# A change to a kernel

A Trainium2 kernel in raw Bass. Each change is traced through the code before it is run; then its result is given, and at the end why.

## The inputs

From the reference program:

~~~python
kernel_name = 'mk_xattn_ffn_d2_seqx_r8_8733a9'
~~~

The reference program's inputs, by name, type and shape:

~~~text
x: float32 [8, 128, 128]
ctx_1024: float32 [8, 128, 128]
L0_xattn_wqg: float32 [128]
L0_xattn_bqg: float32 [128]
L0_xattn_wkg: float32 [128]
L0_xattn_bkg: float32 [128]
L0_xattn_wvg: float32 [128]
L0_xattn_bvg: float32 [128]
L0_xattn_wql: float32 [128]
L0_xattn_bql: float32 [128]
L0_xattn_wkl: float32 [128]
L0_xattn_bkl: float32 [128]
L0_xattn_wvl: float32 [128]
L0_xattn_bvl: float32 [128]
L0_xattn_wp: float32 [128]
L0_xattn_bp: float32 [128]
L0_ffn_sim_matrix: float32 [128, 16]
L0_ffn_gates: float32 [16]
L0_ffn_q_proj: float32 [16, 128, 64]
L0_ffn_k_proj: float32 [16, 128, 64]
L0_ffn_v_proj: float32 [16, 128, 64]
L0_ffn_o_proj: float32 [16, 64, 128]
L1_xattn_Wk: float32 [128, 128]
L1_xattn_bk: float32 [128]
L1_xattn_Wq: float32 [128, 128]
L1_xattn_bq: float32 [128]
L1_xattn_Wc: float32 [128, 128]
L1_xattn_bc: float32 [128]
L1_ffn_Wg: float32 [128, 8]
L1_ffn_W1: float32 [8, 128, 176]
L1_ffn_W2: float32 [8, 128, 176]
L1_ffn_W3: float32 [8, 176, 128]
L1_ffn_Ws1: float32 [128, 352]
L1_ffn_Ws2: float32 [128, 352]
L1_ffn_Ws3: float32 [352, 128]
~~~

## The kernel

This version passes the check below. Parts that the changes do not touch are left out, as marked.

~~~python
import math
from contextlib import ExitStack
import concourse.bass as bass
from concourse import mybir
F32 = mybir.dt.float32
F32R = mybir.dt.float32r
BF16 = mybir.dt.bfloat16
I32 = mybir.dt.int32
ALU = mybir.AluOpType
ACT = mybir.ActivationFunctionType
AX = mybir.AxisListType
NB = 8
T = 128
C = 128
H0, D0 = 4, 32
E0, HD = 16, 64
H1, D1 = 16, 8
E1, HID = 8, 176
HS = 2 * HID
HALF = NB // 2
EPS = 1e-5
NEG = -1e30
RUP = HS + E1 * HID
NSHARED = HS // 128
NROUTED = E1 * HID // 128
NCH = NSHARED + NROUTED + 1
S0_SCALE = C ** -0.5
A_SCALE = HD ** -0.5
S1_SCALE = D1 ** -0.5
Q3 = 4 * NB + 3
NU = 2 * NB
F4 = Q3 + 23
LAST = F4 + 2 * NCH + 4
ON_POOL = 2 * NCH - 2
WQG, BQG, WQL, BQL, WVG, BVG, WVL, BVL, WP = range(9)
R_BP, R_BC, R_BK, R_BQ = range(4)
def bc(ap, axis, n):
    a = ap.unsqueeze(axis)
    shape = list(a.shape)
    shape[axis] = n
    return a.to_broadcast(shape)
def build(nc, x_d, ctx_d, ctxT_d, cols_d, rows_d, kv_d, wattn_d, wqkv_d, wo_d, wa_d, wb_d, wdn_d, wg_d, out_d):
    starts, ends = {}, {}
    with ExitStack() as ctx:
        def sb(name, shape, dt=F32):
            t = ctx.enter_context(nc.sbuf_tensor(name, shape, dt))
            ends[name] = nc.sbuf_base
            starts[name] = nc.sbuf_base - math.prod(shape[1:]) * mybir.dt.size(dt)
            return t
        def over(name, shape, dt, under, skip=0):
            at = starts[under] + skip
            assert at + math.prod(shape[1:]) * mybir.dt.size(dt) <= ends[under]
            return nc.alloc_sbuf_tensor_at(name, shape, dt, offset=at)
        def sem(name):
            return ctx.enter_context(nc.semaphore(name))
        xr = sb("xr", [T, NB, C])
# ... lines 57 to 64 left out
        wattn = sb("wattn", [C, 3, C])
# ... lines 66 to 71 left out
        ident = sb("ident", [128, 128])
# ... lines 73 to 85 left out
        st = sb("st", [128, 4, NB, 6])
# ... lines 87 to 141 left out
        yq = sb("yq", [T, H1, D1])
        yT = sb("yT", [C, 2, T])
        vT = exT[:, 0, :, :].rearrange("p a n -> p (a n)").rearrange("p (v n) -> p v n", v=2)
        bd = exT[:, 1, :, :].rearrange("p a n -> p (a n)").rearrange("p (f v i n) -> p f v i n", f=2, v=2, i=HALF)
# ... lines 146 to 161 left out
        psum = ctx.enter_context(nc.psum_tensor("psum", [128, 8, 512], F32))
        PB = [psum[:, i, :] for i in (0, 4, 1, 5, 2, 6, 7, 3)]
# ... lines 164 to 179 left out
        k1_used = sem("k1_used"); s_used = sem("s_used"); x1_ready = sem("x1_ready"); lg_used = sem("lg_used")
        x2_ready = sem("x2_ready"); klo_ready = sem("klo_ready"); khi_ready = sem("khi_ready"); x3_ready = sem("x3_ready"); xbc_ready = sem("xbc_ready")
        nmx_ready = sem("nmx_ready"); mixw_ready = sem("mixw_ready")
        k1_ready = sem("k1_ready"); sim2_ready = sem("sim2_ready"); simsum_ready = sem("simsum_ready")
        ssq_ready = sem("ssq_ready"); simr_ready = sem("simr_ready"); simn_ready = sem("simn_ready")
        egate_ready = sem("egate_ready"); vT_ready = sem("vT_ready")
        xn1_ready = sem("xn1_ready"); s_ready = sem("s_ready"); sc_ready = sem("sc_ready"); sce_ready = sem("sce_ready")
        bd_ready = sem("bd_ready"); att_ready = sem("att_ready")
        xn2_ready = sem("xn2_ready"); xn2T_ps = sem("xn2T_ps"); xn2T_ready = sem("xn2T_ready")
        lg_ps = sem("lg_ps"); gin_ready = sem("gin_ready"); gex_ready = sem("gex_ready")
        parts_ready = sem("parts_ready"); rwT_ps = sem("rwT_ps"); rwT_ready = sem("rwT_ready")
        rb_ready = sem("rb_ready"); hm_ready = sem("hm_ready"); qkv_done = sem("qkv_done")
        qk_ready = sem("qk_ready"); qkT_ps = sem("qkT_ps"); qkT_ready = sem("qkT_ready")
        s2_ps = sem("s2_ps"); s2_ready = sem("s2_ready"); p2_ready = sem("p2_ready"); pn_ready = sem("pn_ready")
        pT2_ps = sem("pT2_ps"); pT2_ready = sem("pT2_ready"); aT_ps = sem("aT_ps"); aT_ready = sem("aT_ready")
        mix_ready = sem("mix_ready"); o_ready = sem("o_ready")
        kp_ready = sem("kp_ready"); ksp_ready = sem("ksp_ready"); ksT_ps = sem("ksT_ps"); ks_ready = sem("ks_ready")
        xn3_ready = sem("xn3_ready"); xn3T_ps = sem("xn3T_ps"); xn3T_ready = sem("xn3T_ready")
        qp_ready = sem("qp_ready"); qsp_ready = sem("qsp_ready"); qsT_ps = sem("qsT_ps"); qs_ready = sem("qs_ready")
        vm_ready = sem("vm_ready")
        s3_ready = sem("s3_ready"); mx3_ready = sem("mx3_ready"); msp_ready = sem("msp_ready")
        mT_ps = sem("mT_ps"); mT_ready = sem("mT_ready"); sT_ready = sem("sT_ready"); ex_ready = sem("ex_ready")
        pv_done = sem("pv_done"); y_ready = sem("y_ready"); z_ps = sem("z_ps"); z_used = sem("z_used"); yT_ps = sem("yT_ps")
        yT_ready = sem("yT_ready"); c_ready = sem("c_ready")
        xn4_ready = sem("xn4_ready"); xn4T_ps = sem("xn4T_ps"); xn4T_ready = sem("xn4T_ready")
        rt_ps = sem("rt_ps"); rt_used = sem("rt_used"); rin_ready = sem("rin_ready"); rex_ready = sem("rex_ready")
        wparts_ready = sem("wparts_ready"); wT_ps = sem("wT_ps"); wT_ready = sem("wT_ready")
        up_ready = sem("up_ready"); gated_ready = sem("gated_ready"); prod_ready = sem("prod_ready")
        hid_ready = sem("hid_ready"); hhi_ready = sem("hhi_ready"); hlo_ready = sem("hlo_ready")
        x4hi_ready = sem("x4hi_ready"); x4lo_ready = sem("x4lo_ready")
        whi_ready = sem("whi_ready"); wlo_ready = sem("wlo_ready"); wdlo_ready = sem("wdlo_ready"); down_done = sem("down_done")
        out_ready = sem("out_ready"); stored = sem("stored")
        def bs(hf):
            return slice(HALF * hf, HALF * hf + HALF)
        def head_rows(h):
            return slice(D0 * h, D0 * h + D0)
        def chunk_rows(ch):
            return min(128, RUP - 128 * ch)
        def is_routed(k):
            return NSHARED <= k % NCH < NSHARED + NROUTED
        def n_routed(k):
            return NROUTED * (k // NCH) + min(max(k % NCH + 1 - NSHARED, 0), NROUTED)
        def routed_chunk(r):
            return (r - 1) // NROUTED * NCH + NSHARED + (r - 1) % NROUTED
        def tail(hf):
            return Q3 + 2 * (HALF * hf + HALF - 1) + 10
        def quarter(j):
            return slice(32 * j, 32 * j + 32)
        def score_bank(j):
            return 2 * (j % 2)
        def turned_score_bank(j):
            return 4 + 3 * (j % 2)
        def key_bank(hf):
            return 0 if hf else 5
        def turned_key_bank(b):
            return (6, 7, 7, 3, 7, 3, 7, 3)[b]
        def keys_of(hf):
            return slice(HALF * H1 * hf, HALF * H1 * hf + HALF * H1)
        def query_bank(b):
            return 7 if b < HALF else 6
        def router_bank(hf):
            return 5 if hf else 6
        def weights_in(hf):
            return tail(hf) + 9
        def b_read(eng, k):
            if is_routed(k):
                eng.wait_ge(prod_ready, n_routed(k))
            else:
                eng.wait_ge(hid_ready, k + 1)
        block = ctx.enter_context(nc.Block())
        @block.sync
        def _(sp):
            sp.dma_start(xr[:, bs(0), :], x_d[:, bs(0), :]).then_inc(ld_x[0], 16)
            sp.dma_start(cx[:, bs(0), :], ctx_d[:, bs(0), :]).then_inc(ld_ctx[0], 16)
            sp.dma_start(xr[:, bs(1), :], x_d[:, bs(1), :]).then_inc(ld_x[1], 16)
            sp.dma_start(cx[:, bs(1), :], ctx_d[:, bs(1), :]).then_inc(ld_ctx[1], 16)
            sp.dma_start(rowv[:, :], rows_d.partition_broadcast(128)).then_inc(ld_vec, 16)
            sp.dma_start(cxT[:, :], ctxT_d).then_inc(ld_ctxT, 16)
            sp.dma_start(wattn[:, :, :], wattn_d).then_inc(ld_attn, 16)
            sp.dma_start(wqkv[:, :, :], wqkv_d).then_inc(ld_qkv, 16)
            sp.dma_start(wo[:, :, :], wo_d).then_inc(ld_o, 16)
# ... lines 261 to 271 left out
        def _(pool):
            steps = [0]
            def link(ins):
                steps[0] += 1
                ins.then_inc(pool_step, 1)
                pool.wait_ge(pool_step, steps[0])
# ... lines 278 to 282 left out
            def power(dst, src, signal):
                nc.gpsimd.tensor_tensor(dst, src, m16[:, 0:src.shape[1]], ALU.pow).then_inc(signal, 1)
            def rstd_of(n, k, b0, b1):
                pool.wait_ge(ve_ready, n)
                power(rstd[:, k, b0:b1], ve[:, k, b0:b1], rstd_ready)
# ... lines 288 to 305 left out
            def fill_vm(b):
                if b >= 2:
                    pool.wait_ge(pv_done, b - 1)
                nc.gpsimd.tensor_copy(vm[:, b % 2, :, 0:D1], cx[:, b, :].rearrange("p (h i) -> p h i", i=D1)).then_inc(vm_ready, 1)
            def add_bc(b):
                pool.wait_ge(xn3_ready, b + 1)
                nc.gpsimd.tensor_tensor(xr[:, b, :], xr[:, b, :], rows[:, R_BC, :], ALU.add).then_inc(xbc_ready, 1)
            pool.wait_ge(ld_ctx[0], 16)
            pool.wait_ge(ld_ctx[1], 16)
# ... lines 315 to 319 left out
            def low_part(dst, src, hi):
                return nc.gpsimd.tensor_tensor(dst, src, hi.bitcast(F32), ALU.subtract)
            def split_x4(hf):
                cols4 = slice(512 * hf, 512 * hf + 512)
                pool.wait_ge(x4hi_ready, hf + 1)
                low_part(x4lo[:, cols4], xn4T[:, cols4], x4hi[:, cols4]).then_inc(x4lo_ready, 1)
            def split_up(ch):
                c = slice(128 * ch, 128 * ch + chunk_rows(ch))
                pool.wait_ge(whi_ready, ch + 1)
                low_part(walo[:, c], wa[:, c], wahi[:, c])
                low_part(wblo[:, c], wb[:, c], wbhi[:, c]).then_inc(wlo_ready, 1)
            def split_hidden(k):
                n = chunk_rows(k % NCH)
                pool.wait_ge(hhi_ready, k + 1)
                if k >= 3:
                    pool.wait_ge(down_done, k - 2)
                low_part(hlo[0:n, k % 3, :], hid[0:n, k % 2, :], hhi[0:n, k % 3, :]).then_inc(hlo_ready, 1)
# ... lines 337 to 350 left out
        def _(act):
# ... lines 352 to 356 left out
            def scaled_values(v, w, b):
                act.wait_ge(ld_ctxT, 16)
                nc.scalar.activation(vT[:, v, :], cxT[:, :], ACT.Identity, bias=cols[:, b:b + 1],
                                     scale=cols[:, w:w + 1]).then_inc(vT_ready, 1)
            def exp_channels(hf):
                act.wait_ge(sc_ready, hf + 1)
                nc.scalar.activation(sc2[:, hf, :, :, :], sc[:, hf, :, :, :], ACT.Exp, scale=S0_SCALE).then_inc(sce_ready, 1)
            def take_xn2T(hf):
                act.wait_ge(xn2T_ps, hf + 1)
                nc.scalar.activation(xn2T[:, bs(hf), :].rearrange("p b t -> p (b t)"), PB[6 + hf][:, :], ACT.Copy).then_inc(xn2T_ready, 1)
            def gate_exp(hf):
                act.wait_ge(gin_ready, hf + 1)
                nc.scalar.activation(gex[:, 0:HALF, :], gin[:, 0:HALF, :], ACT.Exp).then_inc(gex_ready, 1)
            def take_rwT(hf):
                act.wait_ge(rwT_ps, hf + 1)
                nc.scalar.activation(rwT[:, bs(hf), :].rearrange("p b t -> p (b t)"), PB[7 if hf else 2][:, 0:256].bitcast(BF16), ACT.Copy).then_inc(rwT_ready, 1)
            def high_keys(hf):
                act.wait_ge(kp_ready, hf + 1)
                nc.scalar.activation(ksp[:, keys_of(hf), 0:4:2, :].bitcast(F32R), bc(PB[key_bank(hf)][:, :].rearrange("p (h d) -> p h d", d=D1), 2, 2),
                                     ACT.Copy).then_inc(khi_ready, 1)
            def repeat_low_keys(hf):
                act.wait_ge(klo_ready, hf + 1)
                nc.scalar.activation(ksp[:, keys_of(hf), 3, :], ksp[:, keys_of(hf), 1, :], ACT.Copy).then_inc(ksp_ready, 1)
            def take_ks(b):
                act.wait_ge(ksT_ps, b + 1)
                nc.scalar.activation(ks[:, b, :, :].rearrange("p g t -> p (g t)"), PB[turned_key_bank(b)][:, :], ACT.Copy).then_inc(ks_ready, 1)
            scaled_values(0, WVG, BVG)
            exp_channels(0)
# ... lines 385 to 388 left out
            nc.scalar.activation(identb[:, :], ident[:, :], ACT.Copy)
            nc.scalar.activation(sel[:, :, :], bc(part16[:, :], 2, 128), ACT.Copy).then_inc(c_sel, 1)
            repeat_low_keys(0)
            take_ks(0)
# ... lines 393 to 402 left out
            def wide_marks():
                nc.scalar.activation(sel2[:, :, :, :].rearrange("p r j d -> p (r j) d"), bc(part16[:, :], 2, HD), ACT.Copy)
                nc.scalar.activation(selw[:, :, :], bc(part8[:, :], 2, HID), ACT.Copy).then_inc(c_sel, 1)
                nc.scalar.activation(sel4[:, :, :], bc(part4[:, :], 2, 128), ACT.Copy).then_inc(c_sel, 1)
            def take_qkv(b):
                act.wait_ge(qkv_done, 4 * b + 4)
                if b >= 2:
                    act.wait_ge(aT_ps, b - 1)
                bank = PB[0 if b % 2 == 0 else 2]
                nc.scalar.activation(qk[:, b % 2, :], bank[:, 0:2 * HD], ACT.Copy)
                nc.scalar.activation(v2[:, b % 2, :, :], bc(bank[:, 2 * HD:3 * HD], 1, 2), ACT.Copy).then_inc(qk_ready, 1)
            def take_qkT(b):
                act.wait_ge(qkT_ps, b + 1)
                if b >= 2:
                    act.wait_ge(s2_ps, b - 1)
                nc.scalar.activation(qkT[:, b % 2, :, :].rearrange("p a t -> p (a t)"), PB[1][0:HD, 0:2 * T], ACT.Copy).then_inc(qkT_ready, 1)
            def exp2(b):
                act.wait_ge(s2_ready, b + 1)
                act.wait_ge(nmx_ready, b + 1)
                if b >= 2:
                    act.wait_ge(pT2_ps, b - 1)
                nc.scalar.activation(pn[:, b % 2, :], s2[:, b % 2, :], ACT.Exp, bias=nmx2[:, b:b + 1], scale=A_SCALE,
                                     accum_out=den2[:, b:b + 1]).then_inc(p2_ready, 1)
            def take_pT(b):
                act.wait_ge(pT2_ps, b + 1)
                if b >= 2:
                    act.wait_ge(aT_ps, b - 1)
                nc.scalar.activation(pT2[:, b % 2, :], PB[3][:, 0:T], ACT.Copy).then_inc(pT2_ready, 1)
            def take_aT(b):
                act.wait_ge(aT_ps, b + 1)
                if b >= 2:
                    act.wait_ge(mix_ready, 2 * (b - 1))
                nc.scalar.activation(aT[:, b % 2, :], PB[3][:, 0:T], ACT.Copy).then_inc(aT_ready, 1)
            def take_xn3T(b):
                act.wait_ge(xn3T_ps, b + 1)
                if b >= 1:
                    act.wait_ge(qp_ready, b)
                nc.scalar.activation(xn3T[:, :], PB[query_bank(b)][:, 0:T], ACT.Copy).then_inc(xn3T_ready, 1)
            def take_qs(b):
                act.wait_ge(qsT_ps, b + 1)
                nc.scalar.activation(qs[:, b, :, :].rearrange("p g t -> p (g t)"), PB[query_bank(b)][:, :], ACT.Copy).then_inc(qs_ready, 1)
            def exp3(h):
                b, p = h // 2, h % 2
                act.wait_ge(sT_ready, h + 1)
                if b >= 2:
                    act.wait_ge(pv_done, b - 1)
                nc.scalar.activation(exT[:, b % 2, 2 * p:2 * p + 2, :], turned_pair, ACT.Exp).then_inc(ex_ready, 1)
            def take_mT(b):
                act.wait_ge(mT_ps, b + 1)
                if b >= 2:
                    act.wait_ge(sT_ready, 2 * (b - 1))
                nc.scalar.activation(mT[:, b % 2, :], PB[1][:, 0:T], ACT.Copy).then_inc(mT_ready, 1)
            def take_y(b):
                act.wait_ge(pv_done, b + 1)
                if b >= 1:
                    act.wait_ge(z_ps, b)
                nc.scalar.activation(ysb[:, :, :].rearrange("p g t -> p (g t)"), PB[3][:, :], ACT.Copy).then_inc(y_ready, 1)
            def take_yT(b):
                act.wait_ge(yT_ps, b + 1)
                if b >= 2:
                    act.wait_ge(c_ready, b - 1)
                nc.scalar.activation(yT[:, b % 2, :], PB[5][:, 0:T], ACT.Copy).then_inc(yT_ready, 1)
            def take_xn4T(hf):
                act.wait_ge(xn4T_ps, hf + 1)
                nc.scalar.activation(xn4T[:, 512 * hf:512 * hf + 512], PB[router_bank(hf)][:, :], ACT.Copy).then_inc(xn4T_ready, 1)
                act.wait_ge(xn4T_ready, hf + 1)
                nc.scalar.activation(x4hi[:, 512 * hf:512 * hf + 512], xn4T[:, 512 * hf:512 * hf + 512], ACT.Copy).then_inc(x4hi_ready, 1)
            def high_weights(ch):
                n = chunk_rows(ch)
                c = slice(128 * ch, 128 * ch + n)
                if ch == 0:
                    act.wait_ge(ld_up, 48)
                    act.wait_ge(ld_dn, 32)
                    act.wait_ge(ksT_ps, NB)
                    act.wait_ge(sT_ready, NU)
                nc.scalar.activation(wahi[:, c], wa[:, c], ACT.Copy)
                nc.scalar.activation(wbhi[:, c], wb[:, c], ACT.Copy)
                nc.scalar.activation(wdhi[0:n, ch, :], wdn[0:n, ch, :], ACT.Copy).then_inc(whi_ready, 1)
            def high_hidden(k):
                n = chunk_rows(k % NCH)
                act.wait_ge(hid_ready, k + 1)
                if k >= 3:
                    act.wait_ge(down_done, k - 2)
                nc.scalar.activation(hhi[0:n, k % 3, :], hid[0:n, k % 2, :], ACT.Copy).then_inc(hhi_ready, 1)
            def router_exp(hf):
                act.wait_ge(rin_ready, hf + 1)
                nc.scalar.activation(gex[:, 0:HALF, 0:E1], gin[:, 0:HALF, 0:E1], ACT.Exp).then_inc(rex_ready, 1)
            def take_wT(hf):
                act.wait_ge(wT_ps, hf + 1)
                nc.scalar.activation(wT[:, 512 * hf:512 * hf + 512], PB[router_bank(hf)][:, 0:256].bitcast(BF16), ACT.Copy).then_inc(wT_ready, 1)
            def silu(k):
                act.wait_ge(up_ready, k + 1)
                if k >= 2:
                    b_read(act, k - 2)
                n = chunk_rows(k % NCH)
                nc.scalar.activation(gated[0:n, k % 2, :], PB[0 if k % 2 == 0 else 2][0:n, :], ACT.Silu).then_inc(gated_ready, 1)
            def result(hf):
                act.wait_ge(down_done, NCH * (hf + 1))
                nc.scalar.activation(outT[:, hf, :], PB[5 if hf else 6][:, :], ACT.Copy).then_inc(out_ready, 1)
            for s in range(LAST):
                if s - F4 in (NCH + 3, 2 * NCH + 3):
# ... lines 504 to 516 left out
                        exp2(b)
                    if s == 4 * b + 9:
                        take_pT(b)
                    if s == 4 * b + 10:
                        take_aT(b)
                    if s == 4 * b + 16:
                        take_xn3T(b)
                    if s == 4 * b + 19:
                        take_qs(b)
                if s == 7:
                    gate_exp(1)
                if 0 <= s - Q3 - 3 < NU:
                    exp3(s - Q3 - 3)
                for b in range(NB):
                    if s == Q3 + 2 * b + 5:
                        take_y(b)
                    if s == Q3 + 2 * b + 7:
                        take_yT(b)
                    if s == Q3 + 2 * b + 2:
                        take_mT(b)
                for hf in range(2):
                    if s == tail(hf):
                        take_xn4T(hf)
                    if s == tail(hf) + 5:
                        router_exp(hf)
                    if s == weights_in(hf):
                        take_wT(hf)
                if 0 <= s - F4 + 3 < NCH:
                    high_weights(s - F4 + 3)
                if 0 <= s - F4 < 2 * NCH:
                    silu(s - F4)
                if 0 <= s - F4 - 1 < 2 * NCH:
                    high_hidden(s - F4 - 1)
        @block.vector
        def _(dve):
            steps = [0]
            def link(ins):
                steps[0] += 1
                ins.then_inc(dve_step, 1)
                dve.wait_ge(dve_step, steps[0])
            V = nc.vector
            def stats(k, b0, b1):
                for b in range(b0, b1):
                    ins = V.bn_stats(st[:, k, b, :], xr[:, b, :])
                link(ins)
                for b in range(b0, b1):
                    ins = V.bn_aggr(mv[:, k, b, :], st[:, k, b, :])
                link(ins)
                V.tensor_scalar(ve[:, k, b0:b1], mv[:, k, b0:b1, 1], EPS, None, ALU.add).then_inc(ve_ready, 1)
            def normalise(dst, k, b0, b1, n, signal):
                dve.wait_ge(rstd_ready, n)
                for b in range(b0, b1):
                    ins = V.tensor_scalar(dst[:, b, :], xr[:, b, :], mv[:, k, b, 0:1], rstd[:, k, b:b + 1],
                                          ALU.subtract, ALU.mult)
                ins.then_inc(signal, 1)
            def greatest(l, vi, e, n):
                link(V.tensor_reduce(gv[:, vi, 0:n], l, AX.X, ALU.max))
                link(V.tensor_tensor(ga[:, 0:n, 0:e], l, bc(gv[:, vi, 0:n], 2, e), ALU.is_equal))
            def earliest(f, vi, e, n):
                link(V.tensor_tensor(ga[:, 0:n, 0:e], ga[:, 0:n, 0:e], bc(order[:, E0 - e:E0], 1, n), ALU.mult))
                link(V.tensor_reduce(gv[:, vi, 0:n], ga[:, 0:n, 0:e], AX.X, ALU.max))
                link(V.tensor_tensor(f, ga[:, 0:n, 0:e], bc(gv[:, vi, 0:n], 2, e), ALU.is_equal))
            def two_best(e, n, step):
                l, a, b, rest = lg[:, 0:n, 0:e], f1[:, 0:n, 0:e], f2[:, 0:n, 0:e], rw[:, 0:n, 0:e]
# ... lines 581 to 584 left out
                if step == 2:
                    link(V.scalar_tensor_tensor(out=rest, in0=a, scalar=-1e30, in1=l, op0=ALU.mult, op1=ALU.add))
                    greatest(rest, 2, e, n)
                if step == 3:
                    earliest(b, 3, e, n)
                    link(V.tensor_tensor(a, a, b, ALU.add))
            def weigh(e, n, mask):
                p = rw[:, 0:n, 0:e]
                link(V.tensor_tensor(p, gex[:, 0:n, 0:e], mask, ALU.mult))
                link(V.tensor_reduce(gv[:, 4, 0:n], p, AX.X, ALU.add))
                link(V.reciprocal(gv[:, 5, 0:n], gv[:, 4, 0:n]))
                link(V.tensor_tensor(p, p, bc(gv[:, 5, 0:n], 2, e), ALU.mult))
            def three_parts(e, n, into, b0):
                p = rw[:, 0:n, 0:e]
                for j in range(3):
                    part = into[:, b0:b0 + n, j * e:j * e + e]
                    ins = V.tensor_copy(part, p)
                    if j < 2:
                        link(ins)
                        link(V.tensor_tensor(p, p, part, ALU.subtract))
                return ins
            def prepare():
                dve.wait_ge(ld_vec, 16 * 6)
                dve.wait_ge(c_ones, 1)
                V.tensor_scalar(wp2[:, :], cols[:, WP:WP + 1], 2.0, None, ALU.mult)
                V.tensor_scalar(rows[:, R_BQ, :], rows[:, R_BQ, :], S1_SCALE, None, ALU.mult)
                V.tensor_scalar(kb[:, 0, :], kv[:, 1, :], float(T), None, ALU.mult)
                V.tensor_scalar(kb[:, 1, :], kv[:, 3, :], float(T), None, ALU.mult)
                V.tensor_tensor(sim2[:, :], sim, sim, ALU.mult).then_inc(sim2_ready, 1)
            def marks():
                dve.wait_ge(c_id, 1)
                V.tensor_reduce(part16[:, :], ident[:, 0:3 * E0].rearrange("p (m e) -> p e m", m=3), AX.X, ALU.add)
                V.tensor_reduce(part8[:, :], ident[:, 0:3 * E1].rearrange("p (m e) -> p e m", m=3), AX.X, ALU.add)
                V.tensor_reduce(part4[:, :], ident[:, :].rearrange("p (j a g) -> p g j a", j=4, a=8)[:, :, :, 0:2], AX.XY, ALU.add).then_inc(c_part, 1)
            def sim_norm():
                dve.wait_ge(simsum_ready, 1)
                V.tensor_scalar(sim2[:, :], PB[7][:, 0:E0], 1e-24, None, ALU.max).then_inc(ssq_ready, 1)
            def gate_levels():
                dve.wait_ge(egate_ready, 1)
                link(V.tensor_scalar(sgate[:, :], sgate[:, :], 1.0, None, ALU.add))
                V.reciprocal(sgate[:, :], sgate[:, :])
# ... lines 626 to 659 left out
            def low_keys(hf):
                dve.wait_ge(khi_ready, hf + 1)
                V.tensor_tensor(ksp[:, keys_of(hf), 1, :], PB[key_bank(hf)][:, :].rearrange("p (h d) -> p h d", d=D1),
                                ksp[:, keys_of(hf), 0, :], ALU.subtract).then_inc(klo_ready, 1)
            def channel_softmax(hf):
                w = sc[:, hf, :, :, :].rearrange("p v i e -> p (v i) e")
                e = sc2[:, hf, :, :, :].rearrange("p v i e -> p (v i) e")
                dve.wait_ge(zeroed, 1)
                dve.wait_ge(sce_ready, hf + 1)
                link(V.tensor_reduce(cs[:, hf, :], e, AX.X, ALU.add))
                link(V.reciprocal(cs[:, hf, :], cs[:, hf, :]))
                link(V.scalar_tensor_tensor(out=w, in0=e, scalar=wp2[:, 0:1], in1=bc(cs[:, hf, :], 2, D0), op0=ALU.mult, op1=ALU.mult))
            def turn_heads(hf):
                w = sc[:, hf, :, :, :].rearrange("p v i e -> p (v i) e")
                for h in range(H0):
                    r = head_rows(h)
                    ins = V.transpose(bd[r, hf, :, :, r].rearrange("p v i e -> p (v i) e"), w[r, :, :])
                ins.then_inc(bd_ready, 1)
            def after_channels(hf):
                dve.wait_ge(att_ready, hf + 1)
                x = xr[:, bs(hf), :].rearrange("p b c -> p (b c)")
                V.tensor_tensor(x, x, PB[4 + hf][:, :], ALU.add).then_inc(x1_ready, 1)
                dve.wait_ge(x1_ready, hf + 1)
                stats(1, HALF * hf, HALF * hf + HALF)
            def norms(hf):
                n = hn[:, bs(hf)]
                link(V.tensor_tensor(n, rstd[:, 1, bs(hf)], rstd[:, 1, bs(hf)], ALU.mult))
                link(V.scalar_tensor_tensor(out=n, in0=n, scalar=float(C), in1=mv[:, 1, bs(hf), 1], op0=ALU.mult, op1=ALU.mult))
                V.tensor_scalar(n, n, 1e-24, None, ALU.max).then_inc(hn_ready, 1)
# ... lines 689 to 742 left out
            def scale_hidden(i):
                b, q = i // 4, i % 4
                dve.wait_ge(rb_ready, i + 1)
                if i >= 8:
                    dve.wait_ge(qkv_done, i - 7)
                V.tensor_tensor(hm[:, b % 2, 4 * q:4 * q + 4, :], bc(xn2T[:, b, :], 1, 4),
                                PB[4 if i % 2 == 0 else 6][:, :].rearrange("p (e t) -> p e t", e=4), ALU.mult).then_inc(hm_ready, 1)
            def split(src, dst, hi, lo):
                s4 = bc(src[:, :].rearrange("p (h d) -> p h d", d=D1), 2, 2)
                link(V.tensor_copy(dst[:, :, hi, :].bitcast(F32R), s4))
                return V.tensor_tensor(dst[:, :, lo, :], s4, dst[:, :, hi, :], ALU.subtract)
            def split_q(b):
                dve.wait_ge(qp_ready, b + 1)
                if b >= 1:
                    dve.wait_ge(qsT_ps, b)
                link(V.scalar_tensor_tensor(out=qf[:, :], in0=PB[query_bank(b)][:, 0:C], scalar=S1_SCALE, in1=rows[:, R_BQ, :],
                                            op0=ALU.mult, op1=ALU.add))
                split(qf, qsp, slice(0, 2), slice(2, 4)).then_inc(qsp_ready, 1)
            def softmax2_max(b):
                dve.wait_ge(s2_ps, b + 1)
                V.tensor_tensor_reduce(s2[:, b % 2, :], PB[1][:, 0:T], causal[:, :], 1.0, NEG, ALU.add, ALU.max,
                                       mx2[:, b:b + 1]).then_inc(s2_ready, 1)
                dve.wait_ge(s2_ready, b + 1)
                V.tensor_scalar(nmx2[:, b:b + 1], mx2[:, b:b + 1], -A_SCALE, None, ALU.mult).then_inc(nmx_ready, 1)
            def softmax2_norm(b):
                dve.wait_ge(p2_ready, b + 1)
                link(V.reciprocal(rden2[:, b:b + 1], den2[:, b:b + 1]))
                V.tensor_scalar(pn[:, b % 2, :], pn[:, b % 2, :], rden2[:, b:b + 1], None, ALU.mult).then_inc(pn_ready, 1)
            def mix(b, i):
                dve.wait_ge(mixw_ready, 2 * b + i + 1)
                dve.wait_ge(aT_ready, b + 1)
                if b >= 1:
                    dve.wait_ge(o_ready, b)
                V.tensor_tensor(mixT[:, 4 * i:4 * i + 4, :], bc(aT[:, b % 2, :], 1, 4),
                                PB[5][:, :].rearrange("p (r t) -> p r t", r=4), ALU.mult).then_inc(mix_ready, 1)
            def after_mixture(b):
                dve.wait_ge(o_ready, b + 1)
                V.tensor_tensor(xr[:, b, :], xr[:, b, :], PB[5][:, 0:C], ALU.add).then_inc(x2_ready, 1)
                dve.wait_ge(x2_ready, b + 1)
                stats(2, b, b + 1)
            def softmax3(h):
                b, p = h // 2, h % 2
                dve.wait_ge(s3_ready, h + 1)
                if b >= 2:
                    dve.wait_ge(msp_ready, b - 1)
                V.tensor_reduce(negm[:, b % 2, 2 * p:2 * p + 2, :], score_pair.rearrange("p j (g k) -> p j g k", g=4),
                                AX.X, ALU.max, negate=True).then_inc(mx3_ready, 1)
            def split_m(b):
                if b == 0:
                    dve.wait_ge(zeroed, 4)
                else:
                    dve.wait_ge(mT_ps, b)
                dve.wait_ge(mx3_ready, 2 * b + 2)
                link(V.tensor_copy(msp[:, :, 0:4].bitcast(F32R), negm[:, b % 2, :, :]))
                V.tensor_tensor(msp[:, :, 4:8], negm[:, b % 2, :, :], msp[:, :, 0:4], ALU.subtract).then_inc(msp_ready, 1)
            def divide(b):
                dve.wait_ge(z_ps, b + 1)
                bank = PB[3][:, :].rearrange("p (h c) -> p h c", c=32)
                link(V.reciprocal(ry[:, :], bank[:, :, D1]))
                if b >= 1:
                    dve.wait_ge(yT_ps, b)
                V.tensor_tensor(yq[:, :, :], bank[:, :, 0:D1], bc(ry[:, :], 2, D1), ALU.mult).then_inc(z_used, 1)
            def after_attention(b):
                dve.wait_ge(c_ready, b + 1)
                dve.wait_ge(xbc_ready, b + 1)
                V.tensor_tensor(xr[:, b, :], xr[:, b, :], PB[5][:, 0:C], ALU.add).then_inc(x3_ready, 1)
                dve.wait_ge(x3_ready, b + 1)
                stats(3, b, b + 1)
            def route(hf, step):
                if step == 0:
                    dve.wait_ge(rt_ps, hf + 1)
                    V.tensor_copy(lg[:, 0:HALF, 0:E1], PB[router_bank(hf)][:, 0:HALF * E1].rearrange("p (b e) -> p b e", e=E1)).then_inc(rt_used, 1)
                    dve.wait_ge(rt_used, hf + 1)
                two_best(E1, HALF, step)
                if step == 3:
                    V.tensor_tensor(gin[:, 0:HALF, 0:E1], lg[:, 0:HALF, 0:E1], bc(gv[:, 0, 0:HALF], 2, E1), ALU.subtract).then_inc(rin_ready, 1)
            def route_weights(hf, step):
                if step == 0:
                    dve.wait_ge(rex_ready, hf + 1)
                    weigh(E1, HALF, f1[:, 0:HALF, 0:E1])
                if step == 1:
                    dve.wait_ge(zeroed, 3)
                    three_parts(E1, HALF, wparts, HALF * hf).then_inc(wparts_ready, 1)
            def hidden(k):
                ch = k % NCH
                n = chunk_rows(ch)
# ... lines 829 to 838 left out
            def low_down(ch):
                n = chunk_rows(ch)
                dve.wait_ge(whi_ready, ch + 1)
                V.tensor_tensor(wdlo[0:n, ch, :], wdn[0:n, ch, :], wdhi[0:n, ch, :].bitcast(F32), ALU.subtract).then_inc(wdlo_ready, 1)
            def low_hidden(k):
                n = chunk_rows(k % NCH)
                dve.wait_ge(hhi_ready, k + 1)
                dve.wait_ge(down_done, k - 2)
                dve.wait_ge(hlo_ready, k)
                V.tensor_tensor(hlo[0:n, k % 3, :], hid[0:n, k % 2, :], hhi[0:n, k % 3, :].bitcast(F32), ALU.subtract).then_inc(hlo_ready, 1)
# ... lines 849 to 851 left out
            for s in range(LAST):
# ... lines 853 to 873 left out
                    after_channels(1)
                if s == 3:
                    normalise(xnb, 1, HALF, NB, 4, xn2_ready)
                    norms(1)
                if s == 6:
                    gate(1, 0)
                if 6 <= s < 12:
                    gate(1, s - 5)
                if 0 <= s - Q3 < NU:
                    softmax3(s - Q3)
                for b in range(NB):
                    if s == Q3 + 2 * b + 1:
                        split_m(b)
                    if s == Q3 + 2 * b + 6:
                        divide(b)
                    if s == Q3 + 2 * b + 8:
                        after_attention(b)
                    if s == Q3 + 2 * b + 9:
                        normalise(xnb, 3, b, b + 1, 5 + NB + b, xn4_ready)
                for hf in range(2):
                    if 0 <= s - tail(hf) - 1 < 4:
                        route(hf, s - tail(hf) - 1)
                    if 0 <= s - tail(hf) - 6 < 2:
                        route_weights(hf, s - tail(hf) - 6)
                if 0 <= s - F4 < 2 * NCH:
                    hidden(s - F4)
                if 0 <= s - F4 + 2 < NCH:
                    low_down(s - F4 + 2)
                if ON_POOL <= s - F4 - 1 < 2 * NCH:
                    low_hidden(s - F4 - 1)
        @block.tensor
        def _(pe):
            mm = nc.tensor.matmul
            tr = nc.tensor.transpose
            pe.wait_ge(c_ones, 1)
            def sum_keys(hf):
                pe.wait_ge(ld_ctx[hf], 16)
                for i in range(HALF):
                    b = HALF * hf + i
                    for h in range(H0):
                        r = head_rows(h)
                        last = mm(PB[1 + 2 * hf][r, D0 * i:D0 * i + D0], ones[:, 0:D0], cx[:, b, r], start=True, stop=True)
                last.then_inc(k1_ready, 1)
            def sum_queries(hf):
                pe.wait_ge(xn1_ready, hf + 1)
                for i in range(HALF):
                    b = HALF * hf + i
                    for h in range(H0):
                        r = head_rows(h)
                        mm(PB[2 * hf][r, D0 * i:D0 * i + D0], xna[:, b, r], cx[:, b, r], start=True, stop=True)
                        last = mm(PB[2 * hf][r, HALF * D0 + i:HALF * D0 + i + 1], xna[:, b, r], ones[:, 0:1], start=True, stop=True)
                last.then_inc(s_ready, 1)
            def add_rows(bank, r):
                pe.wait_ge(ld_vec, 16 * 6)
                pe.wait_ge(c_id, 1)
                mm(bank[:, :], ident[:, :], bc(rows[:, r, :], 1, HALF), start=True, stop=False)
            def project_keys(hf):
                if hf == 1:
# ... lines 932 to 935 left out
                for i in range(HALF):
                    b = HALF * hf + i
                    last = mm(PB[key_bank(hf)][:, C * i:C * i + C], cxT[:, T * b:T * b + T], wattn[:, 0, :], start=False, stop=(i == HALF - 1))
                last.then_inc(kp_ready, 1)
            def turn_keys(b):
# ... lines 941 to 949 left out
                for g in range(4):
                    heads = ksp[:, H1 * b + 4 * g:H1 * b + 4 * g + 4, :, :].rearrange("p j a d -> p (j a d)")
                    last = tr(PB[turned_key_bank(b)][:, T * g:T * g + T], heads, ident[:, :])
                last.then_inc(ksT_ps, 1)
            def attend_channels(hf):
                pe.wait_ge(bd_ready, hf + 1)
                for i in range(HALF):
                    b = HALF * hf + i
                    for v in range(2):
                        last = mm(PB[4 + hf][:, C * i:C * i + C], vT[:, v, T * b:T * b + T], bd[:, hf, v, i, :],
                                  start=False, stop=(v == 1 and i == HALF - 1))
                last.then_inc(att_ready, 1)
            def turn_x2(hf):
                pe.wait_ge(ks_ready, 7 if hf else 1)
                pe.wait_ge(xn2_ready, hf + 1)
                for i in range(HALF):
                    last = tr(PB[6 + hf][:, T * i:T * i + T], xnb[:, HALF * hf + i, :], ident[:, :])
                last.then_inc(xn2T_ps, 1)
# ... lines 968 to 988 left out
            pe.wait_ge(sim2_ready, 1)
            mm(PB[7][:, 0:E0], ones[:, :], sim2[:, :], start=True, stop=True).then_inc(simsum_ready, 1)
            add_rows(PB[4], R_BP)
            project_keys(0)
# ... lines 993 to 1032 left out
            def turn_qk(b):
                if b >= 1:
                    pe.wait_ge(s2_ready, b)
                else:
                    pe.wait_ge(lg_used, 1)
                pe.wait_ge(qk_ready, b + 1)
                tr(PB[1][0:HD, 0:T], qk[:, b % 2, 0:HD], ident[:, :])
                tr(PB[1][0:HD, T:2 * T], qk[:, b % 2, HD:2 * HD], ident[:, :]).then_inc(qkT_ps, 1)
            def scores2(b):
                pe.wait_ge(qkT_ready, b + 1)
                mm(PB[1][:, 0:T], qkT[:, b % 2, 0, :], qkT[:, b % 2, 1, :], start=True, stop=True).then_inc(s2_ps, 1)
            def turn_p(b):
                if b >= 1:
                    pe.wait_ge(aT_ready, b)
                else:
                    pe.wait_ge(ks_ready, NB)
                pe.wait_ge(pn_ready, b + 1)
                tr(PB[3][:, 0:T], pn[:, b % 2, :], ident[:, :]).then_inc(pT2_ps, 1)
            def attend2(b):
                pe.wait_ge(pT2_ready, b + 1)
                mm(PB[3][:, 0:T], v2[:, b % 2, :, :].rearrange("p j d -> p (j d)"), pT2[:, b % 2, :], start=True, stop=True).then_inc(aT_ps, 1)
            def spread_pairs(b, i):
                if i == 0:
# ... lines 1056 to 1066 left out
            def project_o(b):
                if b == 0:
                    pe.wait_ge(ld_o, 16)
                pe.wait_ge(mix_ready, 2 * b + 2)
                for r in range(E0 // 2):
                    last = mm(PB[5][:, 0:C], mixT[:, r, :], wo[:, r, :], start=(r == 0), stop=(r == E0 // 2 - 1))
                last.then_inc(o_ready, 1)
            def turn_x3(b):
                if b == 0:
                    pe.wait_ge(rwT_ready, 2)
                elif b == HALF:
                    pe.wait_ge(hm_ready, 4 * NB)
                else:
                    pe.wait_ge(qs_ready, b)
                pe.wait_ge(xn3_ready, b + 1)
                tr(PB[query_bank(b)][:, 0:T], xna[:, b, :], ident[:, :]).then_inc(xn3T_ps, 1)
            def project_q(b):
                pe.wait_ge(xn3T_ready, b + 1)
                mm(PB[query_bank(b)][:, 0:C], xn3T[:, :], wattn[:, 1, :], start=True, stop=True).then_inc(qp_ready, 1)
            def turn_q(b):
                pe.wait_ge(qsp_ready, b + 1)
                for g in range(4):
                    last = tr(PB[query_bank(b)][:, T * g:T * g + T], qsp[:, 4 * g:4 * g + 4, :, :].rearrange("p j a d -> p (j a d)"), ident[:, :])
                last.then_inc(qsT_ps, 1)
            def scores3(h):
# ... lines 1092 to 1098 left out
                for g in range(4):
                    for j in (2 * p, 2 * p + 1):
                        last = mm(PB[score_bank(j)][:, T * g:T * g + T], qs[quarter(j), b, g, :], ks[quarter(j), b, g, :], start=True, stop=True)
                last.then_inc(s3_ready, 1)
            def turn_m(b):
                if b == 0:
                    pe.wait_ge(s2_ready, NB)
                else:
                    pe.wait_ge(mT_ready, b)
                pe.wait_ge(msp_ready, b + 1)
                tr(PB[1][:, 0:T], msp[:, :, :].rearrange("p j c -> p (j c)"), ident[:, :]).then_inc(mT_ps, 1)
            def turned_scores(h):
                b, p = h // 2, h % 2
# ... lines 1112 to 1117 left out
                for g in range(4):
                    for j in (2 * p, 2 * p + 1):
                        mm(PB[turned_score_bank(j)][:, T * g:T * g + T], ks[quarter(j), b, g, :], qs[quarter(j), b, g, :], start=(g == 0), stop=False)
                pe.wait_ge(mT_ready, b + 1)
                for g in range(4):
                    for j in (2 * p, 2 * p + 1):
                        last = mm(PB[turned_score_bank(j)][:, T * g:T * g + T], sel4[quarter(j), g, :], mT[quarter(j), b % 2, :], start=False, stop=(g == 3))
                last.then_inc(sT_ready, 1)
            def attend3(b):
                pe.wait_ge(ex_ready, 2 * b + 2)
                pe.wait_ge(vm_ready, b + 1)
                if b == 0:
                    pe.wait_ge(aT_ready, NB)
                else:
                    pe.wait_ge(z_used, b)
                for g in range(4):
                    for j in range(4):
                        last = mm(PB[3][quarter(j), T * g:T * g + T], vm[:, b % 2, 4 * g + j, :], exT[:, b % 2, j, T * g:T * g + T], start=True, stop=True)
                last.then_inc(pv_done, 1)
            def turn_y(b):
                pe.wait_ge(y_ready, b + 1)
                for g in range(4):
                    last = tr(PB[3][:, T * g:T * g + T], ysb[:, g, :], ident[:, :])
                last.then_inc(z_ps, 1)
            def turn_divided(b):
                if b == 0:
                    pe.wait_ge(x2_ready, NB)
                else:
                    pe.wait_ge(x3_ready, b)
                pe.wait_ge(z_used, b + 1)
                tr(PB[5][:, 0:T], yq[:, :, :].rearrange("p h d -> p (h d)"), ident[:, :]).then_inc(yT_ps, 1)
            def project_c(b):
                pe.wait_ge(yT_ready, b + 1)
                mm(PB[5][:, 0:C], yT[:, b % 2, :], wattn[:, 2, :], start=True, stop=True).then_inc(c_ready, 1)
            def turn_x4(hf):
                if hf:
                    pe.wait_ge(x3_ready, NB)
                else:
                    pe.wait_ge(qs_ready, NB)
                pe.wait_ge(xn4_ready, HALF * hf + HALF)
                for i in range(HALF):
                    last = tr(PB[router_bank(hf)][:, T * i:T * i + T], xnb[:, HALF * hf + i, :], ident[:, :])
                last.then_inc(xn4T_ps, 1)
            def router(hf):
                pe.wait_ge(xn4T_ready, hf + 1)
                if hf == 0:
                    pe.wait_ge(ld_up, 48)
                for i in range(HALF):
                    b = HALF * hf + i
                    last = mm(PB[router_bank(hf)][:, E1 * i:E1 * i + E1], xn4T[:, T * b:T * b + T], wg[:, :], start=True, stop=True)
                last.then_inc(rt_ps, 1)
            def turn_w(hf):
                pe.wait_ge(rt_used, hf + 1)
                pe.wait_ge(wparts_ready, hf + 1)
                for i in range(HALF):
                    last = tr(PB[router_bank(hf)][:, 0:256].bitcast(BF16)[:, T * i:T * i + T], wparts[:, HALF * hf + i, :], identb[:, :])
                last.then_inc(wT_ps, 1)
            def up(k):
                hf, ch = k // NCH, k % NCH
                n = chunk_rows(ch)
                c0 = 128 * ch
                cols4 = slice(512 * hf, 512 * hf + 512)
                def three(bank, hi, lo):
                    for j, (w, x) in enumerate(((hi, x4hi), (hi, x4lo), (lo, x4hi))):
                        last = mm(bank[0:n, :], w[:, c0:c0 + n], x[:, cols4], start=(j == 0), stop=(j == 2))
                    return last
                if k < 2:
                    pe.wait_ge(mx3_ready, NU)
                    pe.wait_ge(ex_ready, NU)
                    if k == 1:
                        pe.wait_ge(mT_ready, NB)
                else:
                    pe.wait_ge(gated_ready, k - 1)
                    b_read(pe, k - 2)
                pe.wait_ge(x4lo_ready, hf + 1)
                if hf == 0:
                    pe.wait_ge(wlo_ready, ch + 1)
                three(PB[0 if k % 2 == 0 else 2], wahi, walo)
                last = three(PB[7 if k % 2 == 0 else 1], wbhi, wblo)
                if is_routed(k):
                    r = n_routed(k)
                    if r == 1:
                        pe.wait_ge(z_used, NB)
                    if r >= 3:
                        pe.wait_ge(hid_ready, routed_chunk(r - 2) + 1)
                    pe.wait_ge(wT_ready, hf + 1)
                    last = mm(PB[3 if r % 2 == 1 else 4][:, :], selw[:, :, :].rearrange("p e j -> p (e j)")[:, c0 - 128 * NSHARED:c0 - 128 * NSHARED + 128],
                              wT[:, 512 * hf:512 * hf + 512], start=True, stop=True)
                last.then_inc(up_ready, 1)
            def down(k):
# ... lines 1208 to 1215 left out
                for j, (w, h) in enumerate(((wdhi, hhi), (wdlo, hhi), (wdhi, hlo))):
                    if j == 2:
                        pe.wait_ge(hlo_ready, k + 1)
                    last = mm(bank[:, :], w[0:n, ch, :], h[0:n, k % 3, :], start=(ch == 0 and j == 0), stop=(ch == NCH - 1 and j == 2))
                last.then_inc(down_done, 1)
                if ch == 0:
                    pe.wait_ge(x3_ready, HALF * (hf + 1))
                    for i in range(HALF):
                        mm(bank[:, T * i:T * i + T], xr[:, HALF * hf + i, :], ident[:, :], start=False, stop=False)
            spread(0)
            spread(1)
            for s in range(LAST):
# ... lines 1228 to 1252 left out
                    if s == 4 * b + 17:
                        project_q(b)
                    if s == 4 * b + 19:
                        turn_q(b)
                if s + 2 < 4 * NB:
                    spread(s + 2)
                if s < 4 * NB:
                    project(s)
                if 0 <= s - Q3 < NU:
                    scores3(s - Q3)
                if 0 <= s - Q3 - 3 < NU:
                    turned_scores(s - Q3 - 3)
                for b in range(NB):
                    if s == Q3 + 2 * b + 5:
                        attend3(b)
                    if s == Q3 + 2 * b + 6:
                        turn_y(b)
                    if s == Q3 + 2 * b + 7:
                        turn_divided(b)
                    if s == Q3 + 2 * b + 8:
                        project_c(b)
                    if s == Q3 + 2 * b + 2:
                        turn_m(b)
                for hf in range(2):
                    if s == tail(hf):
                        turn_x4(hf)
                    if s == tail(hf) + 1:
                        router(hf)
                    if s == weights_in(hf):
                        turn_w(hf)
                if 0 <= s - F4 < 2 * NCH:
                    up(s - F4)
                if 0 <= s - F4 - 3 < 2 * NCH:
                    down(s - F4 - 3)
def kernel(**inputs):
    import numpy as np
    import concourse.bacc as bacc
# ... lines 1290 to 1295 left out
    laid = {
# ... lines 1297 to 1301 left out
        "kv": kvecs.reshape(4, H0, D0).transpose(1, 0, 2).reshape(H0, 4 * D0),
        "wattn": np.stack([a[xb + n].T for n in ("Wk", "Wq", "Wc")], axis=1),
        "wqkv": np.concatenate([a[fa + n] for n in ("q_proj", "k_proj", "v_proj")], axis=2).transpose(1, 0, 2),
        "wo": a[fa + "o_proj"].reshape(E0 // 2, 2 * HD, C).transpose(1, 0, 2),
# ... lines 1306 to 1309 left out
    }
    nc = bacc.Bacc("TRN2", target_bir_lowering=False, num_devices=1)
    arrays, args = {}, []
    for name, v in laid.items():
        v = np.ascontiguousarray(v)
        arrays[f"{name}_dram"] = v
        args.append(nc.dram_tensor(f"{name}_dram", v.shape, mybir.dt.from_np(v.dtype), kind="ExternalInput").ap())
    out = nc.dram_tensor("out_dram", (C, NB * T), F32, kind="ExternalOutput").ap()
# ... lines 1318 to 1321 left out
~~~

## The check

Each version is built for the chip and then run in the instruction-level simulator with its race detector on. The run must end, and the outputs must be finite and agree with the reference within bounds. A version can fail by a data race, a semaphore race, a deadlock, NaN or inf, wrong values, a read of memory that it has not written, or a refusal by the build. The simulator fills memory that was never written with NaN and refuses most reads of bytes that still belong to an earlier tile. The race detector takes semaphore waits and drains, with what follows from them, as order. Queue order serves between TensorE's matmuls and transposes, except in the row-tile case below; on another engine it does not order a compute instruction's write after an earlier compute instruction's read, whatever the distance. It also counts as data races, when nothing orders them, two engines on one PSUM bank and 32-partition quadrant, reads included; two matmuls from different row tiles of one tiling mode into one bank and quadrant; and two Pool instructions in which different Q7 cores both read or both write the same 16 partitions, the cores being counted from each operand's start partition. A wait on an engine's compute instruction covers its earlier compute instructions. Most reads of SBUF or PSUM bytes last written under another tensor's name are refused, padding included.

## Change 1, to the kernel above

~~~diff
--- before.py
+++ after.py
@@ -200,7 +200,7 @@
         s3_ready = sem("s3_ready"); mx3_ready = sem("mx3_ready"); msp_ready = sem("msp_ready")
         mT_ps = sem("mT_ps"); mT_ready = sem("mT_ready"); sT_ready = sem("sT_ready"); ex_ready = sem("ex_ready")
         pv_done = sem("pv_done"); y_ready = sem("y_ready"); z_ps = sem("z_ps"); z_used = sem("z_used"); yT_ps = sem("yT_ps")
-        yT_ready = sem("yT_ready"); c_ready = sem("c_ready")
+        yT_ready = sem("yT_ready"); c_ready = sem("c_ready"); x3_stats = sem("x3_stats")
         xn4_ready = sem("xn4_ready"); xn4T_ps = sem("xn4T_ps"); xn4T_ready = sem("xn4T_ready")
         rt_ps = sem("rt_ps"); rt_used = sem("rt_used"); rin_ready = sem("rin_ready"); rex_ready = sem("rex_ready")
         wparts_ready = sem("wparts_ready"); wT_ps = sem("wT_ps"); wT_ready = sem("wT_ready")
@@ -461,7 +461,10 @@
                 act.wait_ge(yT_ps, b + 1)
                 if b >= 2:
                     act.wait_ge(c_ready, b - 1)
-                nc.scalar.activation(yT[:, b % 2, :], PB[5][:, 0:T], ACT.Copy).then_inc(yT_ready, 1)
+                nc.scalar.activation(yT[:, b % 2, :], PB[1][:, T:2 * T], ACT.Copy).then_inc(yT_ready, 1)
+            def take_x3(b):
+                act.wait_ge(c_ready, b + 1)
+                nc.scalar.activation(xr[:, b, :], PB[5][:, 0:C], ACT.Copy).then_inc(x3_ready, 1)
             def take_xn4T(hf):
                 act.wait_ge(xn4T_ps, hf + 1)
                 nc.scalar.activation(xn4T[:, 512 * hf:512 * hf + 512], PB[router_bank(hf)][:, :], ACT.Copy).then_inc(xn4T_ready, 1)
@@ -532,6 +535,8 @@
                         take_y(b)
                     if s == Q3 + 2 * b + 7:
                         take_yT(b)
+                    if s == Q3 + 2 * b + 8:
+                        take_x3(b)
                     if s == Q3 + 2 * b + 2:
                         take_mT(b)
                 for hf in range(2):
@@ -559,6 +564,8 @@
                 for b in range(b0, b1):
                     ins = V.bn_stats(st[:, k, b, :], xr[:, b, :])
                 link(ins)
+                spread_of(k, b0, b1)
+            def spread_of(k, b0, b1):
                 for b in range(b0, b1):
                     ins = V.bn_aggr(mv[:, k, b, :], st[:, k, b, :])
                 link(ins)
@@ -804,10 +811,9 @@
                 V.tensor_tensor(yq[:, :, :], bank[:, :, 0:D1], bc(ry[:, :], 2, D1), ALU.mult).then_inc(z_used, 1)
             def after_attention(b):
                 dve.wait_ge(c_ready, b + 1)
-                dve.wait_ge(xbc_ready, b + 1)
-                V.tensor_tensor(xr[:, b, :], xr[:, b, :], PB[5][:, 0:C], ALU.add).then_inc(x3_ready, 1)
-                dve.wait_ge(x3_ready, b + 1)
-                stats(3, b, b + 1)
+                V.bn_stats(st[:, 3, b, :], PB[5][:, 0:C]).then_inc(x3_stats, 1)
+                dve.wait_ge(x3_stats, b + 1)
+                spread_of(3, b, b + 1)
             def route(hf, step):
                 if step == 0:
                     dve.wait_ge(rt_ps, hf + 1)
@@ -889,6 +895,7 @@
                     if s == Q3 + 2 * b + 8:
                         after_attention(b)
                     if s == Q3 + 2 * b + 9:
+                        dve.wait_ge(x3_ready, b + 1)
                         normalise(xnb, 3, b, b + 1, 5 + NB + b, xn4_ready)
                 for hf in range(2):
                     if 0 <= s - tail(hf) - 1 < 4:
@@ -1140,18 +1147,25 @@
                     last = tr(PB[3][:, T * g:T * g + T], ysb[:, g, :], ident[:, :])
                 last.then_inc(z_ps, 1)
             def turn_divided(b):
+                if b >= 1:
+                    pe.wait_ge(yT_ready, b)
+                pe.wait_ge(z_used, b + 1)
+                tr(PB[1][:, T:2 * T], yq[:, :, :].rearrange("p h d -> p (h d)"), ident[:, :]).then_inc(yT_ps, 1)
+            def bring_x(b):
                 if b == 0:
                     pe.wait_ge(x2_ready, NB)
                 else:
                     pe.wait_ge(x3_ready, b)
-                pe.wait_ge(z_used, b + 1)
-                tr(PB[5][:, 0:T], yq[:, :, :].rearrange("p h d -> p (h d)"), ident[:, :]).then_inc(yT_ps, 1)
+                    pe.wait_ge(x3_stats, b)
+                pe.wait_ge(xbc_ready, b + 1)
+                mm(PB[5][:, 0:C], ident[:, :], xr[:, b, :], start=True, stop=False)
             def project_c(b):
                 pe.wait_ge(yT_ready, b + 1)
-                mm(PB[5][:, 0:C], yT[:, b % 2, :], wattn[:, 2, :], start=True, stop=True).then_inc(c_ready, 1)
+                mm(PB[5][:, 0:C], yT[:, b % 2, :], wattn[:, 2, :], start=False, stop=True).then_inc(c_ready, 1)
             def turn_x4(hf):
                 if hf:
                     pe.wait_ge(x3_ready, NB)
+                    pe.wait_ge(x3_stats, NB)
                 else:
                     pe.wait_ge(qs_ready, NB)
                 pe.wait_ge(xn4_ready, HALF * hf + HALF)
@@ -1186,6 +1200,7 @@
                     pe.wait_ge(ex_ready, NU)
                     if k == 1:
                         pe.wait_ge(mT_ready, NB)
+                        pe.wait_ge(yT_ready, NB)
                 else:
                     pe.wait_ge(gated_ready, k - 1)
                     b_read(pe, k - 2)
@@ -1268,6 +1283,7 @@
                     if s == Q3 + 2 * b + 6:
                         turn_y(b)
                     if s == Q3 + 2 * b + 7:
+                        bring_x(b)
                         turn_divided(b)
                     if s == Q3 + 2 * b + 8:
                         project_c(b)
~~~

### Trace

1. The diff, hunk by hunk.
- One new semaphore, `x3_stats`.
- `take_yT` reads `PB[1][:, T:2 * T]` instead of `PB[5][:, 0:T]`. A new ScalarE `take_x3(b)` waits `c_ready, b + 1`, copies `PB[5][:, 0:C]` to `xr[:, b, :]` and increments `x3_ready`.
- `take_x3(b)` is issued at s = Q3 + 2b + 8.
- `stats` is split; its tail becomes `spread_of` (aggregate, add EPS, `ve_ready`).
- `after_attention(b)` becomes a `bn_stats` straight from `PB[5][:, 0:C]`, incrementing `x3_stats`, then `spread_of(3, b, b + 1)`.
- Vector waits `x3_ready, b + 1` before `normalise`.
- `turn_divided` writes PB[1] columns T to 2T. `bring_x(b)` puts ident times `xr[:, b, :]` into PB[5] with start=True. `project_c` accumulates with start=False.
- `turn_x4(1)` also waits `x3_stats, NB`, and `up(1)` also waits `yT_ready, NB`.
- `bring_x(b)` is issued at Q3 + 2b + 7, before `turn_divided(b)`.

Left out in whole or in part, and not guessed at: spread_pairs, scores3, turned_scores, down, hidden, and the Pool loop that issues `add_bc`.

2. PB[1] is physical bank 4 and now holds mT in columns 0 to 127 and the turned y in columns 128 to 255. Can TensorE write one half while ScalarE reads the other? With o = s - Q3, `turn_divided(b)` is at o = 2b+7. The preceding `turn_m` is `turn_m(b+2)` at o = 2b+6. At o = 2b+7 TensorE first runs `turned_scores(2b+4)`, which waits `mT_ready` for batch b+2, that is 3 for b=0 and 8 for b=5. For b=6 and b=7, `turned_scores(15)` at o=18 has already waited for 8. ScalarE's read of mT is therefore complete. This direction closes.

3. The other direction is `turn_m(m)` at o = 2m+2 against `take_yT(m-3)`. At the same o the loop over b reaches `project_c(m-3)` first, since 2(m-3)+8 = 2m+2, and it waits `yT_ready, m-2`. Then `turn_m(m)` is issued. For m=3 the wait is 1, for m=7 it is 5. `turn_divided(b)` itself waits `yT_ready, b`. The first use of the upper half, at o=7, follows `turn_m(0)`, which waited `s2_ready, NB`, so Vector's last score read is over. `up(1)` has its added `yT_ready, NB`. PB[1] closes.

4. Is the partial sum in PB[5] preserved? `bring_x` has start=True over 128 columns. The next TensorE write to PB[5] is `project_c` with start=False over the same columns, one `o` later. The transpose between them goes to PB[1], and `attend3` goes to PB[3]. The Trainium skill's PSUM page says that the first matmul clears bits over its bank and that one without the flag adds where the bit is set, so the sum is x plus the projection. The values are right.

5. `bring_x(b)` overwrites bank PB[5] after both readers of batch b-1: it waits `x3_ready, b` (ScalarE) and `x3_stats, b` (Vector). For b=0 it waits `x2_ready, NB`, the last Vector add from PB[5]. `turn_x4(1)`, which uses router bank 5 at o=24, waits both at 8. TensorE against each reader closes.

6. What about the two readers against each other? At o = 2b+8 ScalarE runs
`act.wait_ge(c_ready, b + 1)` then `activation(xr[:, b, :], PB[5][:, 0:C], ...)`.
Vector runs
`dve.wait_ge(c_ready, b + 1)` then `V.bn_stats(st[:, 3, b, :], PB[5][:, 0:C])`.
Both touch PB[5], physical bank 2*... to be settled in step 7, on all 128 partitions and so in all four quadrants. For b=0, both are released by the same increment, `c_ready` = 1.

7. PB lists banks (0, 4, 1, 5, 2, 6, 7, 3), so PB[5] is physical bank 6. Is there an indirect order? ScalarE before `take_x3(0)` at o=8 has `exp3(5)`, which waits `sT_ready, 6`. That comes from TensorE work issued before `project_c(0)`, so it cannot carry completion of a `bn_stats` which itself waits for `c_ready` 1. `take_x3` has no `x3_stats` wait. In the reverse direction, Vector's `x3_ready, b + 1` wait is at o = 2b+9, after its `bn_stats`. Vector work ahead of `after_attention(0)` at o=8 includes `softmax3(8)`, whose scores are TensorE work issued before `project_c(0)`, so no completion of `take_x3(0)` can come through it. For a middle b=4 (both wait 5) and the last b=7 (both wait 8) the pair has the same form; at b=7 softmax3 and exp3 have run out or nearly so, which leaves still less between them. The `x3_ready, b` and `x3_stats, b` waits in `bring_x` join the readers of the previous batch only.

8. Does a read against a read matter? The Trainium skill's PSUM page says that two engines on one bank and quadrant at once collide, ScalarE read with VectorE read included, and that the readers mostly get wrong data. The check counts it as a data race, reads included. The conflict is present for every b, starting at b=0.

9. Remaining places. `xr[:, b, :]` is rewritten by ScalarE after `c_ready`, which follows `bring_x`'s read on TensorE, which follows Pool's `xbc_ready, b + 1`. `normalise` and the residual matmuls in `down` wait `x3_ready`. These close.

10. Deadlock? `bring_x(b)` needs `take_x3(b-1)` and `bn_stats(b-1)` at o = 2b+6, both fed by `project_c(b-1)` already issued. `take_yT(b)` precedes `take_x3(b)` on ScalarE, as `turn_divided(b)` precedes `project_c(b)` on TensorE. No cycle shows in the printed lines; Pool's placement of `add_bc` is not visible. `bn_stats` has a single fp32 PSUM input and an SBUF output, which the PSUM page's access table allows.

11. Weighing. The new sharing of PB[1] is ordered, and the accumulation in PB[5] is sound. The fault is the pair from step 6: a ScalarE copy and a Vector `bn_stats` read bank 6 on the same quadrants, released together by `c_ready` with nothing between them. Its lack of order holds on every schedule, first at b=0. The forecast is a data race reported as a PSUM bank conflict.

Verdict before the run: it fails with a data race (chance of passing: 4 in 100).

### Result

The version failed with a data race.

~~~text
PsumBankConflict: PSUM bank conflict (core 0): Activation READ(psum) and the earlier DVE READ(psum) both use PSUM bank 6, partitions 0-31, and nothing orders them: the earlier instruction is DVE instruction #343 and engine Activation is only synchronized with DVE instructions through #338.
Prior Instruction I-1562 : DVE BNStats wait:S[c_ready]>=1 out=[dt.float32@st_set+144:[[192, 128], [1, 6]]] in=[dt.float32@psum_set+3072:[[4096, 128], [1, 128]]]  update:S[x3_stats]++1
Current Instruction I-547 : ACT Activation wait:S[c_ready]>=1 out=[dt.float32@xr_set:[[1024, 128], [1, 128]]] in=[dt.float32@psum_set+3072:[[4096, 128], [1, 128]], 0, 1, 0] func=ActivationFunctionType.Copy  update:S[x3_ready]++1
~~~

## Trying a fix

Step 6 of the trace found this. In the message, ACT I-547 is `take_x3(0)` and DVE I-1562 is `bn_stats(0)`, instruction #343; both wait `c_ready` 1 and read bank 6, while ACT is synchronized only through #338. `take_x3` has to wait for `x3_stats`.

~~~diff
--- before.py
+++ after.py
@@ -465,4 +465,5 @@
             def take_x3(b):
                 act.wait_ge(c_ready, b + 1)
+                act.wait_ge(x3_stats, b + 1)
                 nc.scalar.activation(xr[:, b, :], PB[5][:, 0:C], ACT.Copy).then_inc(x3_ready, 1)
             def take_xn4T(hf):
~~~

The wait orders each ScalarE read of bank 6 after the Vector read of the same batch, for all eight batches. Vector reaches `bn_stats(b)` before its own wait on `x3_ready, b + 1`, so the printed lines form no cycle. Each count comes from one engine in order. The remaining risk is a left-out wait, or a second race between the moved accesses that the first message hid; the trace's steps 2 to 5 speak against one. Chance of passing: 88 in 100.

The patched version passed the check.

The run confirms that the single wait closes the conflict and that the build, the order of events and the values pass; the patched version was not run on a chip. It cures the fault and keeps both the PB[5] accumulation and the PB[1] sharing. It gives up overlap between the two reads, which the rule forbids anyway. A wait on `x3_ready, b + 1` in `after_attention`, ahead of `bn_stats`, would supply the opposite order; that was not tried.

## Why change 1 failed

Two engines may not access one PSUM bank and 32-partition quadrant at once, reads included. The check states this rule, and the PSUM page of the Trainium skill gives it for the hardware. Before the change, Vector alone read the result of `project_c` in PB[5], in `after_attention`, so there was no pair.

A chip would be exposed too. The page reports that a ScalarE read together with a VectorE read raises `PSUM_COLLISION`, with readers mostly getting wrong data, which here would spoil `xr` or the statistics. Whether the two reads overlap in time in this kernel was not measured.

The trace in hindsight. Steps 6 to 8 decided it, and they hold. Recounted: `turned_scores(2b+4)` waiting for 3 at b = 0 and 8 at b = 5, `project_c(m-3)` at the same o as `turn_m(m)` with waits of 1 and 5, and `exp3(5)` waiting for 6. The patched version settles the doubts over the shared PB[1], the accumulation in PB[5] and deadlock, since it keeps the first two and runs to its end. Step 10 left Pool's placement of `add_bc` open, and step 7 leans on `scores3`, partly left out; the passing run shows that neither hid a second fault.

To carry over. When a change gives one PSUM result a second reader on another engine, check that one read is ordered after the other's completion, by a wait of its own or through other waits; a common wait on the producing matmul releases both together, and two reads of one bank and quadrant already conflict.
